# A change to a kernel

A Trainium2 kernel in raw Bass. Each change is traced through the code before it is run; then its result is given, and at the end why.

## The inputs

From the reference program:

~~~python
kernel_name = 'mk_vit_tower_cls_d4_tok_img768_r4_d547cc'
~~~

The reference program's inputs, by name, type and shape:

~~~text
x: float32 [8, 3, 128, 128]
cls_tok: float32 [1, 1, 192]
L0_tok_w_patch: float32 [768, 192]
L0_tok_b_patch: float32 [192]
L0_tok_g1: float32 [192]
L0_tok_beta1: float32 [192]
L0_tok_w_qkv: float32 [192, 2304]
L0_tok_w_out: float32 [768, 192]
L0_tok_b_out: float32 [192]
L0_tok_g2: float32 [192]
L0_tok_beta2: float32 [192]
L0_tok_w_ff1: float32 [192, 768]
L0_tok_b_ff1: float32 [768]
L0_tok_w_ff2: float32 [768, 192]
L0_tok_b_ff2: float32 [192]
L0_attn_Wq: float32 [192, 768]
L0_attn_Wk: float32 [192, 768]
L0_attn_Wv: float32 [192, 384]
L0_attn_Wg: float32 [192, 384]
L0_attn_Wo: float32 [384, 192]
L0_attn_gn_weight: float32 [384]
L0_attn_gn_bias: float32 [384]
L0_ffn_router_w: float32 [16, 192]
L0_ffn_w1: float32 [192, 3072]
L0_ffn_w2: float32 [3072, 192]
L1_attn_W_Q: float32 [12, 192, 64]
L1_attn_b_Q: float32 [12, 64]
L1_attn_W_K: float32 [12, 192, 64]
L1_attn_b_K: float32 [12, 64]
L1_attn_W_V: float32 [12, 192, 64]
L1_attn_b_V: float32 [12, 64]
L1_attn_W_O: float32 [12, 64, 192]
L1_attn_b_O: float32 [192]
L1_ffn_router_w: float32 [192, 8]
L1_ffn_w1: float32 [8, 192, 768]
L1_ffn_w2: float32 [8, 768, 192]
L2_attn_w_qkv: float32 [576, 192]
L2_attn_b_qkv: float32 [576]
L2_attn_w_proj: float32 [192, 192]
L2_attn_b_proj: float32 [192]
L2_ffn_fc1_w: float32 [768, 192]
L2_ffn_fc1_b: float32 [768]
L2_ffn_fc2_w: float32 [192, 768]
L2_ffn_fc2_b: float32 [192]
L2_ffn_gate_pair: float32 [6, 2, 192]
L2_ffn_atom_in_w: float32 [5, 768, 192]
L2_ffn_atom_in_b: float32 [5, 768]
L2_ffn_atom_out_w: float32 [5, 192, 768]
L2_ffn_atom_out_b: float32 [5, 192]
L2_ffn_balance_bias: float32 [6, 2]
L3_attn_w_q: float32 [8, 192, 96]
L3_attn_w_k: float32 [8, 192, 96]
L3_attn_w_v: float32 [8, 192, 96]
L3_attn_w_o: float32 [8, 96, 192]
L3_attn_rel_emb: float32 [8, 199, 96, 1]
L3_ffn_slots: float32 [64, 192]
L3_ffn_scale: float32 [64]
L3_ffn_fc1_weight: float32 [64, 192, 768]
L3_ffn_fc1_bias: float32 [64, 768]
L3_ffn_fc2_weight: float32 [64, 768, 192]
L3_ffn_fc2_bias: float32 [64, 192]
L3_ffn_norm_weight: float32 [192]
~~~

## The kernel

This version passes the check below. Parts that the changes do not touch are left out, as marked.

~~~python
from contextlib import ExitStack
import numpy as np
import concourse.bass as bass
from concourse import mybir
F32 = mybir.dt.float32
BF16 = mybir.dt.bfloat16
F32R = mybir.dt.float32r
I32 = mybir.dt.int32
ALU = mybir.AluOpType
ACT = mybir.ActivationFunctionType
AX = mybir.AxisListType
B = 8
PATCHES = 64
T = PATCHES + 1
N = B * T
HALF = N // 2
D = 192
KC, KP = 2, 96
MLP = 768
HC = MLP // 128
SLOTS = 64
EPS = 1e-5
WARM = 8
E0, E1, ATOMS, NCLS = 16, 8, 5, 6
# ... lines 25 to 27 left out
ENTRY_MOE0 = 1
ENTRY_MOE1 = ENTRY_MOE0 + 4
# ... lines 30 to 53 left out
    at, out = 0, {}
# ... lines 55 to 61 left out
        self.sem, self.base, self.total = sem, 0, 0
# ... lines 63 to 67 left out
    def at(self, n):
        assert 1 <= n <= self.total, (n, self.total)
        return self.sem, self.base + n
class Order:
    def __init__(self, sem):
        self.sem, self.n = sem, 0
# ... lines 74 to 83 left out
def halves(ap):
    return ap.rearrange("p (u n) -> p u n", u=2)
# ... lines 86 to 89 left out
    for _ in shape[1:-1]:
        ap = ap.unsqueeze(1)
    return ap.to_broadcast(list(shape))
def add_halves(e, dve, ready, added, bank, bias):
    for u in range(2):
        dve.wait_ge(*ready.at(u + 1))
# ... lines 96 to 101 left out
def norm_stage(e, gamma=None, beta=None, split=True):
# ... lines 103 to 111 left out
    e.split_ready = low
# ... lines 113 to 127 left out
        for _ in range(WARM):
# ... lines 129 to 155 left out
    def scalar(act):
# ... lines 157 to 164 left out
        for u in range(parts):
            act.wait_ge(*xn_ready.at(u + 1))
            act.activation(hi[:, :, u, :], xn[:, :, u, :], ACT.Copy).then_inc(high.sem, 1)
    e.add(tensor=tensor, vector=vector, scalar=scalar)
def project_stage(e, units, ready, first=None):
    n = len(units)
    ps_ready = e.sig["proj_ps"].take(n)
    by_act, by_dve = e.sig["proj_by_act"].take((n + 1) // 2), e.sig["proj_by_dve"].take(n // 2)
    e.projected = ([by_act.at((n + 1) // 2)] + ([by_dve.at(n // 2)] if n > 1 else []))
    def tensor(pe):
        def product(i, u):
            rows, parts, _, _ = units[i]
# ... lines 177 to 188 left out
        for i in range(n):
            if i >= 4:
                pe.wait_ge(*(by_dve if i % 2 else by_act).at((i - 4) // 2 + 1))
# ... lines 192 to 194 left out
    def scalar(act):
        for i in range(0, n, 2):
            rows, _, dst, bias = units[i]
            act.wait_ge(*ps_ready.at(i + 1))
            act.activation(halves(dst), e.ps[0:rows, 2 * (i % 4):2 * (i % 4) + 2, 0:HALF], ACT.Identity,
                           bias=0.0 if bias is None else bias).then_inc(by_act.sem, 1)
    def vector(dve):
        for i in range(1, n, 2):
            rows, _, dst, bias = units[i]
            dve.wait_ge(*ps_ready.at(i + 1))
            src = e.ps[0:rows, 2 * (i % 4):2 * (i % 4) + 2, 0:HALF]
            if bias is None:
                dve.tensor_copy(halves(dst), src).then_inc(by_dve.sem, 1)
            else:
                dve.tensor_scalar(halves(dst), src, bias, None, ALU.add).then_inc(by_dve.sem, 1)
    e.add(tensor=tensor, scalar=scalar, vector=vector)
def split_weights(e, weights, ready):
    n = len(weights)
    high_ready, low_ready = e.sig["ffn_up_hi"].take(n), e.sig["ffn_up_lo"].take(n)
    before = e.h_ready
# ... lines 215 to 220 left out
    def high(act, i):
        act.activation(part(e.down_high, i), weights[i], ACT.Copy).then_inc(high_ready.sem, 1)
    v.high = high
    def first_scalar(act):
        for r in list(ready) + list(before):
            act.wait_ge(*r)
        for i in range(3):
            high(act, i)
# ... lines 229 to 238 left out
    def products(pe, i, u, dst):
        wh, wl = part(e.down_high, i), part(e.down_low, i)
        for k in range(KC):
            xh, xl = e.xn_hi[:, k, u * HALF:(u + 1) * HALF], e.xn_lo[:, k, u * HALF:(u + 1) * HALF]
            for m, (w, x) in enumerate(((wh, xh), (wh, xl), (wl, xh))):
# ... lines 244 to 247 left out
    e.add(scalar=first_scalar)
    return v
def project_split_stage(e, v, units):
    n = len(units)
    split_ready = e.split_ready
    ps_ready = e.sig["proj_ps"].take(n)
    by_act, by_dve = e.sig["proj_by_act"].take((n + 1) // 2), e.sig["proj_by_dve"].take(n // 2)
    e.projected = [by_act.at((n + 1) // 2), by_dve.at(n // 2)]
    def banks(i):
        return e.ps[0:units[i][0], 2 * (i % 4):2 * (i % 4) + 2, 0:HALF]
    def tensor(pe):
        pe.wait_ge(*split_ready.at(1))
# ... lines 260 to 262 left out
        pe.wait_ge(*split_ready.at(2))
        for i in range(n):
            pe.wait_ge(*v.low_ready.at(i + 1))
            if i >= 4:
                pe.wait_ge(*(by_dve if i % 2 else by_act).at((i - 4) // 2 + 1))
# ... lines 268 to 270 left out
    def scalar(act):
        for i in range(n):
            act.wait_ge(*ps_ready.at(i + 1))
            if i % 2 == 0:
                act.activation(halves(units[i][1]), banks(i), ACT.Copy).then_inc(by_act.sem, 1)
            if i + 3 < n:
                v.high(act, i + 3)
    def vector(dve):
        for i in range(1, n, 2):
            dve.wait_ge(*ps_ready.at(i + 1))
            dve.tensor_copy(halves(units[i][1]), banks(i)).then_inc(by_dve.sem, 1)
    e.add(tensor=tensor, scalar=scalar, gpsimd=v.gpsimd, vector=vector)
def rotate_stage(e, v, units, perm, ready):
    n = len(units)
    split_ready = e.split_ready
# ... lines 286 to 291 left out
    xh, xl = e.hid_high, e.hid_low
    def swap(pe, i):
# ... lines 294 to 298 left out
        for u in range(2):
            for m, half in enumerate((xh, xl)):
                last = pe.matmul(e.ps[:, 4 + 2 * (i % 2) + u, 0:HALF], e.perm[:, :], halves(half[:, i % 2, :])[:, u, :],
                                 start=(m == 0), stop=(m == 1))
        last.then_inc(swapped.sem, 1)
    def tensor(pe):
        for r in ready:
            pe.wait_ge(*r)
        pe.wait_ge(*split_ready.at(1))
# ... lines 308 to 310 left out
        pe.wait_ge(*split_ready.at(2))
# ... lines 312 to 322 left out
    def scalar(act):
        for i in range(n):
# ... lines 325 to 328 left out
            bias = units[i][0]
            act.activation(halves(x[:, i % 2, :]), e.ps[:, 2 * (i % 2):2 * (i % 2) + 2, 0:HALF], ACT.Identity,
                           bias=0.0 if bias is None else bias).then_inc(x_sb.sem, 1)
            act.wait_ge(*x_sb.at(i + 1))
            act.activation(xh[:, i % 2, :], x[:, i % 2, :], ACT.Copy).then_inc(x_hi.sem, 1)
# ... lines 334 to 345 left out
    def vector(dve):
        dve.wait_ge(*ready[0])
        dve.tensor_copy(e.perm[:, :], perm).then_inc(perm_ready.sem, 1)
        def low(i):
            dve.wait_ge(*x_hi.at(i + 1))
            dve.tensor_tensor(xl[:, i % 2, :], x[:, i % 2, :], xh[:, i % 2, :], ALU.subtract).then_inc(x_lo.sem, 1)
# ... lines 352 to 366 left out
    e.add(tensor=tensor, scalar=scalar, gpsimd=gpsimd, vector=vector)
def attention_stage(e, kind, wv, ready, q_of, k_of, heads, dv, scale, t0=0, b_v=None, causal=None, bias=None,
# ... lines 369 to 399 left out
    def tensor(pe):
        def scores(b):
            if b == 0:
                for r in ready:
# ... lines 404 to 451 left out
    def scalar(act):
        def values(b):
# ... lines 454 to 458 left out
            act.activation(dst, src, ACT.Copy).then_inc(v_sb.sem, 1)
        def turned(b):
# ... lines 461 to 463 left out
            act.activation(pt[0:tn, b % 2, :, 0:hh * tn], e.ps[0:tn, 4:6, 0:hh * tn], ACT.Copy)\
# ... lines 465 to 482 left out
    def vector(dve):
        def before(b):
# ... lines 485 to 509 left out
            else:
                for par in range(2):
                    last = dve.scalar_tensor_tensor(out=z[0:tn, b % 2, par, 0:hh * tn], in0=src[:, par],
                                                    scalar=scale_in, in1=bias[:, par], op0=ALU.mult, op1=ALU.add)
# ... lines 514 to 545 left out
    e.add(tensor=tensor, scalar=scalar, gpsimd=gpsimd, vector=vector)
def out_stage(e, parts, ready, bias=None):
    ps_ready, added = e.sig["out_ps"].take(2), e.sig["h_ready"].take(2)
    def tensor(pe):
        for r in ready:
            pe.wait_ge(*r)
        for u in range(2):
            for j in range(KC):
                for c, (w, rhs) in enumerate(parts):
                    last = pe.matmul(e.ps[0:KP, 4 + 2 * j + u, 0:HALF], w(j), rhs(u),
                                     start=(c == 0), stop=(c == len(parts) - 1))
# ... lines 557 to 563 stand in the diff
    added = e.sig["h_ready"].take(1 if add else 2)
    gated = sig("gated") if expert_of else acted
    hid_hi, hid_lo = sig("hid_hi"), sig("hid_lo")
    up_hi, up_lo, down_hi, down_lo = sig("up_hi"), sig("up_lo"), sig("down_hi"), sig("down_lo")
    for i in range(entries):
        e.up_used.append(up_ps.at(HC * (i + 1)))
        e.down_used.append(down.at(HC * (i + 1)) if i < entries - 1 else out.at(2))
    split_ready = e.split_ready
    def up_w(c):
        w = e.w_up[:, (first + c // HC) % RING, :].rearrange("p (k n) -> p k n", k=KC)
        return w[:, :, 128 * (c % HC):128 * (c % HC) + 128]
    def down_w(c):
        return e.w_down[:, (first + c // HC) % RING, D * (c % HC):D * (c % HC) + D]
    def up_half(half, c):
        return half[0:KP, c % 3, :].rearrange("p (k n) -> p k n", k=KC)
    def down_half(half, c):
        return half[:, c % 4, :]
    def hid(c):
        return e.hid[:, c % 4, :]
    def load(eng, loaded, c):
# ... lines 584 to 598 stand in the diff
            wh, wl = down_half(e.down_high, c), down_half(e.down_low, c)
            for u in range(2):
                for j in range(KC):
                    hh, hl = halves(e.hid_high[:, c % 4, :])[:, u, :], halves(e.hid_low[:, c % 4, :])[:, u, :]
                    for m, (w, x) in enumerate(((wh, hh), (wh, hl), (wl, hh))):
                        last = pe.matmul(e.ps[0:KP, 4 + 2 * j + u, 0:HALF], w[:, KP * j:KP * j + KP], x,
                                         start=(c == 0 and m == 0), stop=(c == n - 1 and m == 2))
                if c == n - 1:
# ... lines 607 to 636 stand in the diff
                if c >= 4:
                    act.wait_ge(*down.at(c - 3))
                act.activation(halves(hid(c)), e.ps[:, 2 * (c % 2):2 * (c % 2) + 2, 0:HALF], func,
                               bias=0.0 if bias is None else bias[:, c:c + 1]).then_inc(acted.sem, 1)
            if c >= 1:
# ... lines 642 to 648 stand in the diff
                load(pool, e.up_loaded, c)
                pool.wait_ge(*up_hi.at(c + 1))
                pool.tensor_tensor(up_half(e.up_low, c), up_w(c), up_half(e.up_high, c), ALU.subtract).then_inc(up_lo.sem, 1)
            if c >= 1:
                load(pool, e.down_loaded, c - 1)
# ... lines 654 to 656 left out
    def vector(dve):
        def high_down(c):
            load(dve, e.down_loaded, c)
# ... lines 660 to 663 left out
        for c in range(n + 1):
            if c < n and expert_of:
                dve.wait_ge(*acted.at(c + 1))
                dve.tensor_tensor(hid(c), hid(c), e.gates[:, expert_of(c), :], ALU.mult).then_inc(gated.sem, 1)
            if c >= 1:
                dve.wait_ge(*gated.at(c))
# ... lines 670 to 674 left out
            if beside:
                beside(dve, c)
        if add is not None:
            dve.wait_ge(*out.at(2))
# ... lines 679 to 684 stand in the diff
    lg_ps, z_ready, p_ready = e.sig["rt_ps"].take(1), e.sig["att_z"].take(1), e.sig["att_p"].take(1)
    g_ready = e.sig["rt_g"].take(1)
    turned, hi_ready, lo_ready = e.sig["rt_turned"].take(1), e.sig["rt_hi"].take(1), e.sig["rt_lo"].take(1)
    rep_ps = e.sig["rt_rep_ps"].take(experts)
    by_act, by_dve = e.sig["rt_rep_act"].take(experts // 2), e.sig["rt_rep_dve"].take(experts // 2)
    e.gated = [by_act.at(experts // 2), by_dve.at(experts // 2)]
    xn_ready = e.xn_ready
    p, m8, left, sm = e.rt_p, e.rt_m8, e.rt_left, e.rt_sum
# ... lines 693 to 699 stand in the diff
        pe.wait_ge(*xn_ready)
        for b in range(B):
            for k in range(KC):
                last = pe.matmul(lg[:, b, :], e.xn[:, k, b * T:(b + 1) * T],
                                 router[0:KP, k * experts:(k + 1) * experts], start=(k == 0), stop=(k == KC - 1))
        last.then_inc(lg_ps.sem, 1)
        pe.wait_ge(*g_ready.at(1))
        for b in range(B):
            last = pe.matmul(e.ps[0:experts, 6 + b // 4, (b % 4) * T:(b % 4 + 1) * T], pv[:, b, :],
                             e.ident[0:T, 0:T], start=True, stop=True)
# ... lines 710 to 721 stand in the diff
    def scalar(act):
        act.wait_ge(*z_ready.at(1))
# ... lines 724 to 730 stand in the diff
        e.dve_order.settle(dve, dve.tensor_reduce(sm[:, :], lg, AX.X, ALU.max))
        dve.tensor_tensor(pv, lg, bc(sm[:, :]), ALU.subtract).then_inc(z_ready.sem, 1)
        dve.wait_ge(*p_ready.at(1))
        for b in range(B):
# ... lines 735 to 747 left out
        src = e.ps[0:experts, 6:8, 0:HALF]
        dve.tensor_copy(halves(gt[0]), src).then_inc(hi_ready.sem, 1)
        dve.wait_ge(*hi_ready.at(1))
        dve.tensor_tensor(halves(gt[1]), src, halves(gt[0]), ALU.subtract)\
# ... lines 752 to 758 stand in the diff
    e = Env()
    e.scratch = scratch
    with ExitStack() as ctx:
        def sb(name, shape, dt=F32):
# ... lines 763 to 773 left out
        def field(name, rows=128):
            at, n = res_at[name]
            return res[0:rows, at:at + n]
# ... lines 777 to 779 left out
        e.field, e.packed = field, packed
        e.ones, e.ident = field("ones"), field("ident")
        w_up = sb("w_up", [128, RING, KC * MLP])
        e.w_up = w_up[0:KP, :, :]
        e.w_down = sb("w_down", [128, RING, HC * D])
# ... lines 785 to 788 left out
        e.up_high, = over(("up_high", [KP, 3, KC * 128]))
        e.xc = sb("xc", [KP, KC, N])
        e.up_low, = over(("up_low", [KP, 3, KC * 128]))
# ... lines 792 to 798 left out
        _, e.xn_hi, e.xn_lo = over(("hidden", [128, 4, N]), ("xn_high", [KP, KC, N]), ("xn_low", [KP, KC, N]))
        work = sb("work", [128, 4680])
        e.work = work
        def part_of(buf):
            def part(at, rows, shape):
# ... lines 804 to 807 left out
                return buf[0:rows, at:at + n].rearrange(f"p ({names}) -> p {names}",
                                                        **{f"d{i}": s for i, s in enumerate(shape)})
# ... lines 810 to 821 left out
        e.one_hot = sb("one_hot", [E0, E0], F32R)
        e.zf = sb("zero_fill", [T, 2, 390])
        e.mx, e.rs = sb("row_max", [T, 2, 6]), sb("row_sum", [T, 2, 2, 6])
        e.rt_p, e.rt_left = sb("rt_p", [T, B, E0]), sb("rt_left", [T, B, E0])
# ... lines 826 to 831 left out
        e.ps = ctx.enter_context(nc.psum_tensor("ps", [128, 8, 512], F32))
# ... lines 833 to 845 left out
        e.up_loaded = [sem(f"up_loaded{i}") for i in range(RING)]
# ... lines 847 to 849 left out
        def add(**k):
            for name, f in k.items():
                progs[name].append(f)
        e.add = add
        e.a = a
        e.nc = nc
        e.sem = sem
        e.sb = sb
        stages = ALL_STAGES[:LAST]
        def first_scalar(act):
            act.wait_ge(e.res_loaded, 16)
            act.wait_ge(e.pack_loaded[0], 16)
            act.dma_start(pack_buf[1][:, 0:pack_at["ret"][1]], a["pack_ret"]).then_inc(e.pack_loaded[1], 16)
        def first_vector(dve):
            e.dve_order.settle(dve, dve.memset(e.eps[:, :], EPS))
            dve.wait_ge(e.res_loaded, 16)
            dve.tensor_copy(e.one_hot[:, :], e.ident[0:E0, 0:E0])
        def first_tensor(pe):
            pe.wait_ge(e.res_loaded, 16)
        def first_gpsimd(pool):
            pool.wait_ge(e.res_loaded, 16)
        add(scalar=first_scalar, vector=first_vector, tensor=first_tensor, gpsimd=first_gpsimd)
# ... lines 872 to 879 left out
        def _(sp):
# ... lines 881 to 887 left out
            for i in range(len(e.up_used)):
                if i >= RING:
                    sp.wait_ge(*e.up_used[i - RING])
                sp.dma_start(e.w_up[:, i % RING, :], a["ffn_up"][i]).then_inc(e.up_loaded[i % RING], 16)
# ... lines 892 to 903 left out
        def _(pe):
# ... lines 905 to 907 left out
        def _(act):
# ... lines 909 to 911 left out
        def _(dve):
# ... lines 913 to 915 left out
        def _(pool):
# ... lines 917 to 926 left out
    e.add(scalar=scalar)
def kc(ap, width):
    return lambda k, lo=0, hi=width: ap[:, k * width + lo:k * width + hi]
def xn_rhs(e, k):
    return lambda u: halves(e.xn[:, k, :])[:, u, :]
# ... lines 932 to 937 left out
def stage_embed(e):
    w = e.packed("tok", "w_patch").rearrange("p (c n) -> p c n", c=6)
    units = [(KP, [(w[:, c, KP * j:KP * j + KP], (lambda u, c=c: halves(e.oT[:, c, :])[:, u, :])) for c in range(6)],
              e.h[:, j, :], e.field("b_patch", KP)[:, j:j + 1]) for j in range(KC)]
    project_stage(e, units, [(e.x_loaded, 16), (e.patch_w_loaded, 16)])
    e.h_ready, e.h_half = e.projected, None
def stage_tok_attn(e):
# ... lines 945 to 947 left out
    norm_stage(e, e.field("g1"), e.field("beta1"))
# ... lines 949 to 953 left out
    out_stage(e, [((lambda j, c=c: wo[:, c, KP * j:KP * j + KP]), (lambda u, c=c: halves(e.oT[:, c, :])[:, u, :]))
                  for c in range(6)], [e.attended], e.field("tok_b_out"))
def stage_tok_ffn(e):
    freed = e.h_ready
    norm_stage(e, e.field("g2"), e.field("beta2"))
    load_pack(e, "rope", freed)
    def add(dve, added):
        for j in range(KC):
            last = dve.scalar_tensor_tensor(
                out=halves(e.h[:, j, :]), in0=e.ps[0:KP, 4 + 2 * j:6 + 2 * j, 0:HALF],
                scalar=e.field("tok_b_ff2")[0:KP, j:j + 1], in1=halves(e.h[:, j, :]), op0=ALU.add, op1=ALU.add)
        e.dve_order.settle(dve, last)
        hv = e.h[:, :, :].rearrange("p k (b t) -> p k b t", t=T)
        dve.tensor_copy(hv[:, :, :, 0], e.field("cls", KP).unsqueeze(2).to_broadcast([KP, KC, B]))\
           .then_inc(added.sem, 1)
    ffn_stage(e, ENTRY_TOK, 1, ACT.Gelu, e.field("tok_b_ff1"), add=add)
def stage_retention(e):
# ... lines 971 to 998 left out
    def vector(dve):
# ... lines 1000 to 1010 left out
        for c in range(C3):
            last = dve.tensor_scalar(o[:, c, :], o[:, c, :], e.field("gn_w")[:, c:c + 1], e.field("gn_b")[:, c:c + 1],
# ... lines 1013 to 1016 left out
    def tensor(pe):
        for i in range(2):
            pe.wait_ge(*sums_ready.at(i + 1))
            pe.matmul(e.ps[:, 6 + i, 0:G], e.field("group_ones"), sums[:, i, :], start=True, stop=True)\
              .then_inc(mean_ps.sem, 1)
    def scalar(act):
# ... lines 1023 to 1025 left out
        act.activation(mean[:, :], e.ps[:, 7, 0:G], ACT.Sqrt, bias=e.eps[:, :], scale=1.0 / (64 * T))\
# ... lines 1027 to 1030 left out
    e.add(tensor=tensor, scalar=scalar, vector=vector)
    wo = pk("wo").rearrange("p (c n) -> p c n", c=3)
    out_stage(e, [((lambda j, c=c: wo[:, c, KP * j:KP * j + KP]), (lambda u, c=c: halves(e.oT[:, c, :])[:, u, :]))
# ... lines 1034 to 1037 left out
            p, x, t = key
            return e.big[x // 8][p, x % 8, t]
    return G()
def stage_moe0(e):
    freed = e.h_ready
# ... lines 1043 to 1051 stand in the diff
    v = split_weights(e, [pk(n, KP).rearrange("p (k n) -> p k n", k=KC)[:, :, 128 * c:128 * c + 128]
                          for n in ("wq", "wk") for c in range(6)], [loaded])
    norm_stage(e)
    wv = kc(pk("wv", KP), 768)
    rotate_stage(e, v, [(e.field(bn)[:, c:c + 1], pk("cos"), pk("sin"), dst[:, c, :])
# ... lines 1057 to 1061 left out
    out_stage(e, [((lambda j, c=c: wo[:, c, KP * j:KP * j + KP]), (lambda u, c=c: halves(e.oT[:, c, :])[:, u, :]))
                  for c in range(6)], [e.attended], e.field("b_o"))
# ... lines 1064 to 1074 left out
        act.dma_start(e.hankel.rearrange("p (h n) -> p h n", n=T),
                      bass.AP(e.scratch.tensor, 0, [[1, T], [2 * T - 1, 8], [1, T]])).then_inc(e.hankel_loaded, 16)
    return sums, write, read
def stage_moe1(e):
    freed = e.h_ready
# ... lines 1080 to 1086 stand in the diff
        if c >= 8:
# ... lines 1088 to 1094 stand in the diff
PADC = 3
def quant_weights(e):
    W = e.packed("quant", "w_qkv").rearrange("p (c n) -> p c n", c=9)
    WP = e.packed("quant", "w_proj", KP).rearrange("p (j n) -> p j n", j=KC)
    spare = e.pack_buf[1]
    at = [e.pack_at["quant"][1]]
# ... lines 1101 to 1110 left out
    v.ready = e.sig["q_wint"].take(1)
    groups = [(W[:, c, :], v.sw[:, c:c + 1], isw[:, c:c + 1], v.w_int[:, D * c:D * c + D]) for c in range(9)] + \
        [(WP[:, j, :], v.swp[:, j:j + 1], iswp[:, j:j + 1], v.wp_int[:, 384 * j:384 * j + 384]) for j in range(KC)]
    def step(dve, n):
# ... lines 1115 to 1125 left out
        last = dve.tensor_scalar(w_int, w, ROUND, QMAX, ALU.subtract, ALU.min)
        if n == len(groups) - 1:
            last.then_inc(v.ready.sem, 1)
    v.step = step
    return v
def stage_quant(e):
    dve_do = lambda dve, ins: e.dve_order.settle(dve, ins)
    v = e.quant
    w_int, wT, wp_int, wpT, ident16, wint_ready = v.w_int, v.wT, v.wp_int, v.wpT, v.ident16, v.ready
# ... lines 1135 to 1145 left out
    s_att, negx0, x15, invx0, tmpi, half = col1(53), col1(54), col1(55), col1(56), col1(57), col1(58)
# ... lines 1147 to 1169 left out
    def w_scalar(act):
        act.wait_ge(*wT_ps.at(1))
        for b in range(3):
            n = min(1024, 2 * 9 * 128 - 1024 * b)
            act.activation(wT[:, 1024 * b:1024 * b + n], ps16(4 + b)[0:KP, 0:n], ACT.Copy)
        act.wait_ge(*wT_ps.at(2))
        act.activation(wpT, ps16(7)[:, 0:PADC * D], ACT.Copy).then_inc(wT_sb.sem, 1)
    norm_stage(e, split=False)
    x_ready = e.xn_ready
    e.add(tensor=w_tensor, scalar=w_scalar)
    e.add(scalar=e.bias_read)
# ... lines 1181 to 1185 left out
    def x_vector(dve):
# ... lines 1187 to 1197 left out
        dve_do(dve, dve.tensor_tensor(bint, bint, e.field("b_qkv"), ALU.mult))
        dve_do(dve, dve.tensor_scalar(bint, bint, ROUND, ROUND, ALU.add, ALU.subtract))
        dve.tensor_copy(half, s_x).then_inc(bint_ready.sem, 1)
    bint_ready = e.sig["q_bint"].take(1)
    e.add(vector=x_vector, gpsimd=peak_gpsimd(1))
# ... lines 1203 to 1219 left out
    def proj_scalar(act):
        act.wait_ge(*bint_ready.at(1))
        for c in range(C):
            act.wait_ge(*proj_ps.at(c + 1))
            act.activation(halves(raw(c)), e.ps[:, 2 * (c % 4):2 * (c % 4) + 2, 0:HALF], ACT.Identity,
                           bias=bint[:, c:c + 1]).then_inc(proj_sb.sem, 1)
# ... lines 1226 to 1256 left out
    def r_scalar(act):
        act.wait_ge(*ratio_ready.at(1))
        for c in range(0, C, 2):
            act.activation(raw(c), raw(c), ACT.Identity, bias=round_col, scale=ratio[:, c:c + 1])\
               .then_inc(biased.sem, 1)
    e.add(tensor=proj_tensor, scalar=proj_scalar)
    e.add(vector=r_vector, scalar=r_scalar, gpsimd=peak_gpsimd(2))
    sg = {n: e.sig["q_" + n].take(B) for n in
          "s_ps x half f2 t q pw e e16 eT_ps eT_sb v_ps v_sb o_ps o_sb".split()}
# ... lines 1266 to 1268 left out
    def bufs(b):
        x, y, i1, i2 = work[4 * (b % 2):4 * (b % 2) + 4]
        return x, y, i1.bitcast(I32), i2.bitcast(I32)
    e16 = e.zf[:, 0, :].bitcast(BF16)
# ... lines 1273 to 1277 left out
    def tensor(pe):
# ... lines 1279 to 1294 left out
        def outputs(b):
            pe.wait_ge(*sg["e16"].at(b + 1))
            if b >= 1:
                pe.wait_ge(*sg["eT_sb"].at(b))
            for i in range(12):
                last = pe.transpose(ps16(5)[0:T, 66 * i:66 * i + T], e16[:, T * i:T * i + T], ident16[0:T, 0:T])
# ... lines 1301 to 1318 left out
    def scalar(act):
        def values(b):
# ... lines 1321 to 1323 left out
            act.activation(v16[:, 384 * (b % 2):384 * (b % 2) + 384], ps16(4)[0:T, 0:384], ACT.Copy)\
# ... lines 1325 to 1328 left out
        for b in range(B):
# ... lines 1330 to 1332 left out
            act.activation(e16, bufs(b)[2], ACT.Copy).then_inc(sg["e16"].sem, 1)
# ... lines 1334 to 1336 left out
            act.activation(eT.rearrange("p (i n) -> p i n", i=12),
                           ps16(5)[0:T, 0:792].rearrange("p (i n) -> p i n", i=12)[:, :, 0:T], ACT.Copy)\
               .then_inc(sg["eT_sb"].sem, 1)
            act.wait_ge(*sg["o_ps"].at(b + 1))
            act.activation(ctx[:, :, b * T:b * T + T], e.ps[:, 6, 0:PADC * T].rearrange("p (c n) -> p c n", c=PADC),
                           ACT.Copy).then_inc(sg["o_sb"].sem, 1)
            if b + 2 < B:
                values(b + 2)
    def gpsimd(pool):
        def sixteenth(b):
# ... lines 1347 to 1353 stand in the diff
            pool.tensor_tensor(i2, i1, i2, ALU.subtract).then_inc(sg["t"].sem, 1)
        def power(b):
            _, _, i1, i2 = bufs(b)
            pool.wait_ge(*sg["q"].at(b + 1))
            pool.wait_ge(*sg["t"].at(b + 1))
            pool.tensor_scalar(i2, i1, -2.0 ** 23, 142 * 2.0 ** 23, ALU.mult, ALU.add).then_inc(sg["pw"].sem, 1)
# ... lines 1360 to 1364 left out
    def vector(dve):
        mark, until = e.dve_order.mark, lambda n: e.dve_order.until(dve, n)
        scores_of = e.ps[0:T, 0:4, 0:PADC * T].rearrange("p g (c n) -> p g c n", c=PADC)
        def peak_of(b):
            dve.wait_ge(*sg["s_ps"].at(b + 1))
            return mark(dve.tensor_reduce(rmx, scores_of, AX.X, ALU.max))
# ... lines 1371 to 1389 stand in the diff
                peak_done = peak_of(b + 1)
            until(step)
            step = mark(dve.tensor_scalar(y, y, x15[0:T, :], 0.5, ALU.max, ALU.mult))
            if more:
# ... lines 1394 to 1401 stand in the diff
            dve.wait_ge(*sg["pw"].at(b + 1))
            dve_do(dve, dve.scalar_tensor_tensor(out=x, in0=x, scalar=negx0[0:T, :], in1=i2.bitcast(F32), op0=ALU.add,
                                                 op1=ALU.mult))
            dve_do(dve, dve.tensor_reduce(rsm, heads3(x), AX.X, ALU.add))
# ... lines 1406 to 1410 left out
            dve.tensor_scalar(i1, y, -0.5, 2.0 ** -17, ALU.add, ALU.add).then_inc(sg["e"].sem, 1)
    e.add(tensor=tensor, scalar=scalar, gpsimd=gpsimd, vector=vector)
    c16_ready = e.sig["q_c16"].take(1)
    def c_vector(dve):
# ... lines 1415 to 1426 left out
        dve_do(dve, dve.tensor_tensor(bint_p, bint_p, e.field("b_proj", KP), ALU.mult))
        dve_do(dve, dve.tensor_scalar(bint_p, bint_p, ROUND, ROUND, ALU.add, ALU.subtract))
        dve.wait_ge(*out_ps.at(1))
        for j in range(KC):
            last = dve.tensor_scalar(halves(e.xc[:, j, :]), e.ps[0:KP, 2 * j:2 * j + 2, 0:HALF],
# ... lines 1432 to 1443 left out
    e.add(vector=c_vector, gpsimd=peak_gpsimd(3), tensor=c_tensor)
    e.h_ready, e.h_half = [added.at(1)], None
    e.pack_b_free = e.h_ready
def stage_routes(e):
    norm_stage(e)
    x_ready = e.xn_ready
    R = 2
# ... lines 1451 to 1455 left out
    gw = e.field("gate_pair", KP).rearrange("p (k r n) -> p k r n", k=KC, r=R)
    gw2 = part(2000, KP, [KC, R * NCLS])
    lens = part(2030, 128, [NC_TOK + R * NCLS])
    lg = part(2100, 128, [R, NCLS, B])
    m = part(2200, 128, [NCLS, B])
    gate = part(2300, 128, [R, NCLS, B])
    H = [part(2400 + 288 * r, 128, [HC, NCLS, B]) for r in range(R)]
    pre = [part(3000 + 288 * i, 128, [HC, NCLS, B]) for i in range(2)]
# ... lines 1464 to 1474 left out
    def g_scalar(act):
# ... lines 1476 to 1478 left out
        act.activation(lg, lg, ACT.Exp).then_inc(p_ready.sem, 1)
# ... lines 1480 to 1488 left out
    def gate_vector(dve):
# ... lines 1490 to 1494 left out
        bal = e.field("balance").rearrange("p (r n) -> p r n", r=R).unsqueeze(3).to_broadcast([128, R, NCLS, B])
        do(dve, dve.tensor_tensor(lg, e.ps[:, 2, 0:96].rearrange("p (r n b) -> p r n b", r=R, b=B), cn, ALU.mult))
        do(dve, dve.tensor_tensor(lg, lg, wn, ALU.mult))
        do(dve, dve.tensor_tensor(lg, lg, bal, ALU.add))
        do(dve, dve.tensor_tensor(m, lg[:, 0], lg[:, 1], ALU.max))
        both = lambda ap: ap.unsqueeze(1).to_broadcast([128, R, NCLS, B])
        dve.tensor_tensor(lg, lg, both(m), ALU.subtract).then_inc(z_ready.sem, 1)
        dve.wait_ge(*p_ready.at(1))
        do(dve, dve.tensor_tensor(m, lg[:, 0], lg[:, 1], ALU.add))
        do(dve, dve.reciprocal(m, m))
        do(dve, dve.tensor_tensor(lg, lg, both(m), ALU.mult))
        do(dve, dve.tensor_tensor(gate[:, 0], lg[:, 0], lg[:, 1], ALU.is_ge))
        do(dve, dve.tensor_scalar(gate[:, 1], gate[:, 0], -1.0, 1.0, ALU.mult, ALU.add))
        do(dve, dve.tensor_tensor(gate, gate, lg, ALU.mult))
    e.add(vector=g_vector)
    def add_patches(dve, added):
        for j in range(KC):
            for u in range(2):
                hp = e.h[:, j, u * HALF:(u + 1) * HALF].rearrange("p (b t) -> p b t", t=T)[:, :, NCLS:]
                last = dve.scalar_tensor_tensor(
                    out=hp, in0=e.ps[0:KP, 4 + 2 * j + u, 0:HALF].rearrange("p (b t) -> p b t", t=T)[:, :, NCLS:],
                    scalar=e.field("fc2_b", KP)[:, j:j + 1], in1=hp, op0=ALU.add, op1=ALU.add)
        last.then_inc(added.sem, 1)
    ffn_stage(e, ENTRY_FC, 1, ACT.Gelu, e.field("fc1_b"), add=add_patches)
    e.add(tensor=g_tensor, scalar=g_scalar, vector=gate_vector)
    up, pre_ready, acted = e.sig["a_up"].take(ATOMS), e.sig["a_pre"].take(ATOMS), e.sig["a_act"].take(ATOMS)
    down, added = e.sig["a_down"].take(ATOMS), e.sig["h_ready"].take(1)
    e.up_used += [up.at(a + 1) for a in range(ATOMS)]
# ... lines 1523 to 1527 left out
    def tensor(pe):
        for a in range(ATOMS):
            entry = ENTRY_ATOM + a
            pe.wait_ge(e.up_loaded[entry % RING], 16 * (entry // RING + 1))
# ... lines 1532 to 1534 left out
            for c in range(HC):
# ... lines 1536 to 1538 left out
            last.then_inc(up.sem, 1)
        pe.wait_ge(*acted.at(ATOMS))
        for a in range(ATOMS):
            entry = ENTRY_ATOM + a
            pe.wait_ge(e.down_loaded[entry % RING], 16 * (entry // RING + 1))
            w = e.w_down[:, entry % RING, :].rearrange("p (c n) -> p c n", c=HC)
            route = 1 if a < 3 else 0
            for c in range(HC):
                last = pe.matmul(e.ps[0:NC_TOK, (4 + a) % 8, 0:D],
                                 H[route][:, c].rearrange("p n b -> p (n b)"), w[:, c, :], start=(c == 0), stop=(c == HC - 1))
# ... lines 1549 to 1558 left out
    def scalar(act):
        for a in range(ATOMS):
            act.wait_ge(*pre_ready.at(a + 1))
            route = 0 if a < 3 else 1
            act.activation(H[route][:, :, classes(a), :], pre[a % 2][:, :, classes(a), :], ACT.Gelu)\
               .then_inc(acted.sem, 1)
        for a in range(ATOMS):
            act.wait_ge(*down.at(a + 1))
            act.activation(rows[:, a * D:a * D + D], e.ps[0:NC_TOK, (4 + a) % 8, 0:D],
                           ACT.Copy).then_inc(rows_sb.sem, 1)
    def vector(dve):
        bias = e.field("atom_in_b").rearrange("p (a c) -> p a c", a=ATOMS)
        for a in range(ATOMS):
            dve.wait_ge(*up.at(a + 1))
            if a >= 2:
                dve.wait_ge(*acted.at(a - 1))
            dve.tensor_tensor(pre[a % 2].rearrange("p c n b -> p c (n b)"),
                              e.ps[:, a % 2, 0:HC * NC_TOK].rearrange("p (c n) -> p c n", c=HC),
                              bias[:, a].unsqueeze(2).to_broadcast([128, HC, NC_TOK]), ALU.add)\
               .then_inc(pre_ready.sem, 1)
        dve.wait_ge(*turned.at(1))
        ob = e.field("atom_out_b", KP).rearrange("p (r k n) -> p r k n", r=R, k=KC)
# ... lines 1581 to 1587 left out
    e.add(tensor=tensor, scalar=scalar, vector=vector)
    e.h_ready, e.h_half = [added.at(1)], None
def stage_rel_attn(e):
    bias = e.zf[0:T, :, 0:4 * T]
    flipped, bias_sb = e.sig["rb_flip"].take(1), e.sig["rb_sb"].take(1)
    h_before = e.h_ready
    def b_vector(dve):
        dve.wait_ge(*flipped.at(1))
        for u in range(2):
            for par in range(2):
                last = dve.tensor_copy(bias[:, par, 2 * u * T:2 * u * T + 2 * T].rearrange("p (h n) -> p h n", n=T),
# ... lines 1599 to 1609 left out
    e.add(vector=b_vector, tensor=b_tensor)
# ... lines 1611 to 1616 left out
    attention_stage(e, "biased", lambda k, g: wv(k, 384 * g, 384 * g + 384), e.projected,
                    attn_qk(e.qT, 96), attn_qk(e.kT, 96), 8, 96, 96 ** -0.5, bias=bias)
    wo = e.packed("rel", "wo", 96).rearrange("p (h n) -> p h n", h=8)
    out_stage(e, [((lambda j, c=c: wo[:, c, KP * j:KP * j + KP]), (lambda u, c=c: halves(e.oT[0:96, c, :])[:, u, :]))
                  for c in range(8)], [e.attended])
def stage_slots(e):
# ... lines 1623 to 1642 left out
    def ones_sum(pe, src, bank):
        for u in range(2):
            for k in range(KC):
                last = pe.matmul(e.ps[0:KP, bank + u, 0:HALF], e.ones[0:KP, 0:KP], halves(src[:, k, :])[:, u, :],
                                 start=(k == 0), stop=(k == KC - 1))
        return last
    def tensor(pe):
# ... lines 1650 to 1659 left out
        for u in range(2):
            for k in range(KC):
                pe.matmul(e.ps[0:S, u, 0:HALF], slT[:, k, :], halves(tok[:, k, :])[:, u, :],
# ... lines 1663 to 1686 left out
    def scalar(act):
# ... lines 1688 to 1690 left out
        for k in range(KC):
            last = act.activation(e.sq[:, k, :], e.xn[:, k, :], ACT.Square, scale=e.field("norm_w", KP)[:, k:k + 1])
# ... lines 1693 to 1695 left out
        act.activation(halves(e.std[:, :]), e.ps[0:KP, 2:4, 0:HALF], ACT.Sqrt).then_inc(s["l_n"].sem, 1)
        act.wait_ge(*s["ms_ps"].at(1))
        act.activation(halves(rms), e.ps[0:KP, 0:2, 0:HALF], ACT.Sqrt, bias=e.eps[0:KP, :], scale=1.0 / D)\
# ... lines 1699 to 1702 left out
    def vector(dve):
        slots = e.field("slots", S)
# ... lines 1705 to 1709 left out
        dve.tensor_scalar(sl[:, :], slots, sn[:, 1:2], e.field("slot_scale", S), ALU.mult, ALU.mult)\
# ... lines 1711 to 1719 left out
        for dst, scale, ready in ((tok, e.std[:, :], "tok"), (xr, rms, "xr")):
            if ready == "xr":
                do(dve, dve.reciprocal(rms, rms))
            for k in range(KC):
                last = dve.scalar_tensor_tensor(out=dst[:, k, :], in0=e.xn[:, k, :],
                                                scalar=e.field("norm_w", KP)[:, k:k + 1], in1=scale,
                                                op0=ALU.mult, op1=ALU.mult)
            last.then_inc(s[ready].sem, 1)
# ... lines 1728 to 1751 left out
        for half in range(2):
# ... lines 1753 to 1755 left out
    e.add(tensor=tensor, scalar=scalar, vector=vector)
    GS = 4
# ... lines 1758 to 1777 left out
    def slot_gpsimd(pool):
# ... lines 1779 to 1784 left out
        def body(i, final):
            for v in range(2):
# ... lines 1787 to 1791 left out
                for half in range(2):
                    rows = slice(64 * half, 64 * half + 64)
                    pool.wait_ge(sig["stat"].sem, 3 * g + half + 1)
# ... lines 1795 to 1799 left out
    def slot_tensor(pe):
        def up(i, v, p):
            g = 2 * i + v
            if p == 0:
                pe.wait_ge(sig["stat"].sem, 3 * g + 3)
                since(pe, sig["h"], g - 1)
            pe.wait_ge(e.slot_loaded[4 * v + p], 16 * (i + 1))
            w = place[4 * v + p].rearrange("p (m n) -> p m n", m=3)
            for m, part in enumerate((2 * p, 2 * p + 1, GS + p)):
                for n in range(2):
                    last = pe.matmul(e.ps[0:GR, 2 * v + n, 0:384], stat[:, v, part, :], w[:, m, 384 * n:384 * n + 384],
                                     start=(p == 0 and m == 0), stop=(p == 1 and m == 2))
            last.then_inc(sig["up"].sem, 1)
# ... lines 1813 to 1840 left out
        def body(i, final):
            for v in range(2):
                nxt = (i, 1) if v == 0 else (i + 1, 0)
                more = v == 0 or not final
# ... lines 1845 to 1858 left out
    def slot_scalar(act):
        def body(i, final):
            for v in range(2):
                g = 2 * i + v
                act.wait_ge(sig["up"].sem, 2 * g + 2)
                since(act, sig["turn1"], g - 1)
                act.activation(hrow[:, v].rearrange("p (n m) -> p n m", n=2), e.ps[0:GR, 2 * v:2 * v + 2, 0:384],
                               ACT.Copy).then_inc(sig["h"].sem, 1)
# ... lines 1867 to 1873 left out
    def slot_vector(dve):
        def out(i, v):
            g = 2 * i + v
            dve.wait_ge(sig["turn2"].sem, g + 1)
            bias = b2[:, :, bass.ds(g * GS, GS)].unsqueeze(3).to_broadcast([KP, KC, GS, B])
# ... lines 1879 to 1881 left out
        def body(i, final):
            for v in range(2):
# ... lines 1884 to 1886 left out
                bias = b1[:, :, bass.ds(g * GS, GS)].unsqueeze(3).to_broadcast([128, HC, GS, B])
# ... lines 1888 to 1899 left out
    def slot_sync(sp):
# ... lines 1901 to 1912 left out
        with sp.Fori(0, GROUPS // 2 - 1) as i:
            for v in range(2):
                for p in range(4):
                    n = 4 * v + p
                    sp.wait_ge(sig["up" if p < 2 else "down"].sem, 2 * (2 * i + v) + p % 2 + 1)
                    sp.dma_start(place[n], e.a["slot_w"][8 * (i + 1) + n]).then_inc(e.slot_loaded[n], 16)
    e.add(gpsimd=slot_gpsimd, tensor=slot_tensor, scalar=slot_scalar, vector=slot_vector, sync=slot_sync)
# ... lines 1920 to 1942 left out
    e.add(tensor=o_tensor, vector=o_vector)
# ... lines 1944 to 1954 left out
    at, n = offsets(fields)
# ... lines 1956 to 1963 left out
def constant_tables():
    f = np.float32
    pos = np.arange(T, dtype=f)
    half = 64
# ... lines 1968 to 1991 left out
def host_layout(i):
# ... lines 1993 to 2010 left out
    a["resident"] = pack_fields(RESIDENT, dict(
# ... lines 2012 to 2017 left out
        router0=rows(i["L0_ffn_router_w"].T), b_q=col(i["L1_attn_b_Q"][:, rope].reshape(-1), 128),
        b_k=col(i["L1_attn_b_K"][:, rope].reshape(-1), 128), b_o=col(i["L1_attn_b_O"], KP),
        router1=rows(i["L1_ffn_router_w"]), b_qkv=col(padded_b.reshape(-1), 128),
# ... lines 2021 to 2058 left out
    up = np.concatenate([top, w1[:, :, 128:].reshape(SLOTS // 2, 128, MLP)], axis=2)
# ... lines 2060 to 2075 left out
~~~

## The check

Each version is built for the chip and then run in the instruction-level simulator with its race detector on. The run must end, and the outputs must be finite and agree with the reference within bounds. A version can fail by a data race, a semaphore race, a deadlock, NaN or inf, wrong values, a read of memory that it has not written, or a refusal by the build. The simulator fills memory that was never written with NaN and refuses most reads of bytes that still belong to an earlier tile.

## Change 1, to the kernel above

~~~diff
--- before.py
+++ after.py
@@ -557,7 +557,7 @@
             last.then_inc(ps_ready.sem, 1)
     e.add(tensor=tensor, vector=lambda dve: add_halves(e, dve, ps_ready, added, 4, bias))
     e.h_ready, e.h_half = [added.at(2)], [added.at(1)]
-def ffn_stage(e, first, entries, func, bias=None, out_bias=None, expert_of=None, ready=(), add=None, beside=None):
+def ffn_stage(e, first, entries, func, bias=None, out_bias=None, expert_of=None, add=None, beside=None, router=None):
     n = entries * HC
     sig = lambda name, count=n: e.sig["ffn_" + name].take(count)
     up_ps, acted, down, out = sig("up"), sig("act"), sig("down", n - 1), sig("out", 2)
@@ -584,15 +584,23 @@
         if c % HC == 0:
             entry = first + c // HC
             eng.wait_ge(loaded[entry % RING], 16 * (entry // RING + 1))
+    def up(pe, c, u):
+        wh, wl = up_half(e.up_high, c), up_half(e.up_low, c)
+        for k in range(KC):
+            xh, xl = e.xn_hi[:, k, u * HALF:(u + 1) * HALF], e.xn_lo[:, k, u * HALF:(u + 1) * HALF]
+            for m, (w, x) in enumerate(((wh, xh), (wh, xl), (wl, xh))):
+                last = pe.matmul(e.ps[:, 2 * (c % 2) + u, 0:HALF], w[:, k, :], x,
+                                 start=(k == 0 and m == 0), stop=(k == KC - 1 and m == 2))
+        return last
+    def first_tensor(pe):
+        for u in range(2):
+            pe.wait_ge(*split_ready.at(u + 1))
+            for c in range(2):
+                pe.wait_ge(*up_lo.at(c + 1))
+                last = up(pe, c, u)
+                if u == 1:
+                    last.then_inc(up_ps.sem, 1)
     def tensor(pe):
-        def up(c, u):
-            wh, wl = up_half(e.up_high, c), up_half(e.up_low, c)
-            for k in range(KC):
-                xh, xl = e.xn_hi[:, k, u * HALF:(u + 1) * HALF], e.xn_lo[:, k, u * HALF:(u + 1) * HALF]
-                for m, (w, x) in enumerate(((wh, xh), (wh, xl), (wl, xh))):
-                    last = pe.matmul(e.ps[:, 2 * (c % 2) + u, 0:HALF], w[:, k, :], x,
-                                     start=(k == 0 and m == 0), stop=(k == KC - 1 and m == 2))
-            return last
         def dn(c):
             pe.wait_ge(*down_lo.at(c + 1))
             pe.wait_ge(*hid_lo.at(c + 1))
@@ -607,30 +615,24 @@
                     last.then_inc(out.sem, 1)
             if c < n - 1:
                 last.then_inc(down.sem, 1)
-        for r in ready:
+        for r in (e.gated if expert_of else ()):
             pe.wait_ge(*r)
-        for u in range(2):
-            pe.wait_ge(*split_ready.at(u + 1))
-            for c in range(2):
-                pe.wait_ge(*up_lo.at(c + 1))
-                last = up(c, u)
-                if u == 1:
-                    last.then_inc(up_ps.sem, 1)
         for c in range(2, n + 2):
             if c < n:
                 pe.wait_ge(*up_lo.at(c + 1))
                 pe.wait_ge(*acted.at(c - 1))
-                up(c, 0)
-                up(c, 1).then_inc(up_ps.sem, 1)
+                up(pe, c, 0)
+                up(pe, c, 1).then_inc(up_ps.sem, 1)
             dn(c - 2)
+    def high_up(act, c):
+        load(act, e.up_loaded, c)
+        if c >= 3:
+            act.wait_ge(*up_ps.at(c - 2))
+        act.activation(up_half(e.up_high, c), up_w(c), ACT.Copy).then_inc(up_hi.sem, 1)
+    def first_scalar(act):
+        for c in range(min(3, n)):
+            high_up(act, c)
     def scalar(act):
-        def high_up(c):
-            load(act, e.up_loaded, c)
-            if c >= 3:
-                act.wait_ge(*up_ps.at(c - 2))
-            act.activation(up_half(e.up_high, c), up_w(c), ACT.Copy).then_inc(up_hi.sem, 1)
-        for c in range(min(3, n)):
-            high_up(c)
         for c in range(n + 1):
             if c < n:
                 act.wait_ge(*up_ps.at(c + 1))
@@ -642,7 +644,7 @@
                 act.wait_ge(*gated.at(c))
                 act.activation(e.hid_high[:, (c - 1) % 4, :], hid(c - 1), ACT.Copy).then_inc(hid_hi.sem, 1)
             if c + 3 < n:
-                high_up(c + 3)
+                high_up(act, c + 3)
     def gpsimd(pool):
         for c in range(n + 1):
             if c < n:
@@ -679,6 +681,9 @@
             add(dve, added)
         else:
             add_halves(e, dve, out, added, 4, out_bias)
+    e.add(tensor=first_tensor, scalar=first_scalar)
+    if router:
+        router()
     e.add(tensor=tensor, scalar=scalar, gpsimd=gpsimd, vector=vector)
     e.h_ready, e.h_half = ([added.at(1)], None) if add else ([added.at(2)], [added.at(1)])
 def router_stage(e, router, experts, topk):
@@ -693,7 +698,7 @@
     gt = [t[0:experts, 0, :] for t in (e.hid_high, e.hid_low)]
     pv = p[:, :, 0:experts]
     lv = left[:, :, 0:experts]
-    lg = e.ps[0:T, 0, 0:B * experts].rearrange("p (b x) -> p b x", b=B)
+    lg = e.ps[0:T, 4, 0:B * experts].rearrange("p (b x) -> p b x", b=B)
     def bc(ap):
         return ap.unsqueeze(2).to_broadcast([T, B, experts])
     def tensor(pe):
@@ -710,12 +715,12 @@
         last.then_inc(turned.sem, 1)
         pe.wait_ge(*lo_ready.at(1))
         for x in range(experts):
-            if x >= 4:
-                pe.wait_ge(*(by_dve if x % 2 else by_act).at((x - 4) // 2 + 1))
+            if x >= 2:
+                pe.wait_ge(*(by_dve if x % 2 else by_act).at(x // 2))
             one = e.one_hot[0:experts, x:x + 1].to_broadcast([experts, 128])
             for u in range(2):
                 for part in range(2):
-                    last = pe.matmul(e.ps[:, 2 * (x % 4) + u, 0:HALF], one,
+                    last = pe.matmul(e.ps[:, 4 + 2 * (x % 2) + u, 0:HALF], one,
                                      halves(gt[part])[:, u, :],
                                      start=(part == 0), stop=(part == 1))
             last.then_inc(rep_ps.sem, 1)
@@ -724,7 +729,7 @@
         act.activation(pv, pv, ACT.Exp).then_inc(p_ready.sem, 1)
         for x in range(0, experts, 2):
             act.wait_ge(*rep_ps.at(x + 1))
-            act.activation(halves(e.gates[:, x, :]), e.ps[:, 2 * (x % 4):2 * (x % 4) + 2, 0:HALF], ACT.Copy)\
+            act.activation(halves(e.gates[:, x, :]), e.ps[:, 4 + 2 * (x % 2):6 + 2 * (x % 2), 0:HALF], ACT.Copy)\
                .then_inc(by_act.sem, 1)
     def vector(dve):
         dve.wait_ge(*lg_ps.at(1))
@@ -752,7 +757,7 @@
            .then_inc(lo_ready.sem, 1)
         for x in range(1, experts, 2):
             dve.wait_ge(*rep_ps.at(x + 1))
-            dve.tensor_copy(halves(e.gates[:, x, :]), e.ps[:, 2 * (x % 4):2 * (x % 4) + 2, 0:HALF])\
+            dve.tensor_copy(halves(e.gates[:, x, :]), e.ps[:, 4 + 2 * (x % 2):6 + 2 * (x % 2), 0:HALF])\
                .then_inc(by_dve.sem, 1)
     e.add(tensor=tensor, scalar=scalar, vector=vector)
 def build(nc, a, scratch, out):
@@ -1043,9 +1048,9 @@
     norm_stage(e)
     load_pack(e, "quant", freed)
     e.gates = gates_view(e)
-    router_stage(e, e.field("router0"), E0, 8)
     owner = [x for x, w in enumerate(WIDTHS0) for _ in range(w // 128)]
-    ffn_stage(e, ENTRY_MOE0, 4, ACT.Gelu_apprx_tanh, expert_of=lambda c: owner[c], ready=e.gated)
+    ffn_stage(e, ENTRY_MOE0, 4, ACT.Gelu_apprx_tanh, expert_of=lambda c: owner[c],
+              router=lambda: router_stage(e, e.field("router0"), E0, 8))
 def stage_rope_attn(e):
     pk = lambda n, rows=128: e.packed("rope", n, rows)
     loaded = (e.pack_loaded[0], 32)
@@ -1080,7 +1085,6 @@
     norm_stage(e)
     load_pack(e, "rel", freed)
     e.gates = gates_view(e)
-    router_stage(e, e.field("router1"), E1, 2)
     e.quant = quant_weights(e)
     bias_sums, bias_write, e.bias_read = rel_bias(e)
     def beside(dve, c):
@@ -1088,7 +1092,8 @@
             e.quant.step(dve, c - 8)
         if c == 30:
             bias_sums(dve)
-    ffn_stage(e, ENTRY_MOE1, E1, ACT.Gelu, expert_of=lambda c: c // HC, ready=e.gated, beside=beside)
+    ffn_stage(e, ENTRY_MOE1, E1, ACT.Gelu, expert_of=lambda c: c // HC, beside=beside,
+              router=lambda: router_stage(e, e.field("router1"), E1, 2))
     e.add(scalar=bias_write)
 QMAX, EPS_Q = 127.0, 1.1920929e-07
 ROUND = 1.5 * 2.0 ** 23
@@ -1347,7 +1352,8 @@
             x, _, i1, i2 = bufs(b)
             pool.wait_ge(*sg["x"].at(b + 1))
             if b >= 2:
-                pool.wait_ge(*sg["e"].at(b - 1))
+                pool.wait_ge(*sg["e16"].at(b - 1))
+            pool.tensor_scalar(i1, x, 0.5, -0.25, ALU.mult, ALU.add).then_inc(sg["half"].sem, 1)
             pool.tensor_scalar(i2, x, 1.0 / 16, -15.0 / 32, ALU.mult, ALU.add).then_inc(sg["f2"].sem, 1)
             pool.wait_ge(*sg["f2"].at(b + 1))
             pool.wait_ge(*sg["half"].at(b + 1))
@@ -1371,19 +1377,12 @@
         def centre(b, peak_done):
             until(peak_done)
             dve.tensor_tensor(heads3(bufs(b)[0]), scores_of, bc(rmx), ALU.subtract).then_inc(sg["x"].sem, 1)
-        def half_of(b):
-            x, _, i1, _ = bufs(b)
-            dve.wait_ge(*sg["x"].at(b + 1))
-            if b >= 2:
-                dve.wait_ge(*sg["e16"].at(b - 1))
-            dve.tensor_scalar(i1, x, 0.5, -0.25, ALU.mult, ALU.add).then_inc(sg["half"].sem, 1)
         dve.wait_ge(*q16_ready.at(1))
         centre(0, peak_of(0))
-        half_of(0)
         for b in range(B):
             more = b + 1 < B
             x, y, i1, i2 = bufs(b)
-            dve.wait_ge(*sg["half"].at(b + 1))
+            dve.wait_ge(*sg["x"].at(b + 1))
             dve.wait_ge(*sg["t"].at(b + 1))
             step = mark(dve.tensor_tensor(y, x, i2, ALU.add))
             if more:
@@ -1394,8 +1393,6 @@
                 centre(b + 1, peak_done)
             until(step)
             dve.tensor_scalar(i1, y, invx0[0:T, :], -0.5, ALU.mult, ALU.add).then_inc(sg["q"].sem, 1)
-            if more:
-                half_of(b + 1)
             dve.wait_ge(*sg["q"].at(b + 1))
             dve_do(dve, dve.scalar_tensor_tensor(out=x, in0=i1, scalar=half_negx0[0:T, :], in1=y, op0=ALU.mult,
                                                  op1=ALU.add))
~~~

### Trace

1. The diff, hunk by hunk.
 - `ffn_stage` signature: `ready` goes, `router` comes.
 - `up` is hoisted. `first_tensor` does up chunks 0 and 1 (banks 0-3, waits `split_ready`, `up_lo`, increments `up_ps`).
 - `tensor` now waits on `e.gated if expert_of else ()` and then starts at c = 2.
 - `high_up` is hoisted. `first_scalar` does chunks 0-2.
 - The adds become first parts, then `router()`, then the rest.
 - Router logits move from bank 0 to bank 4. Replicas move from banks 0-7 (x % 4) to banks 4-7 (x % 2), with a reuse wait from x = 2.
 - `stage_moe0` and `stage_moe1` pass `router=` in place of an earlier call plus `ready=e.gated`.
 - In the quant attention, the `half` instruction moves from DVE to Pool, a Pool wait becomes `e16`, and a DVE wait becomes `x`.

2. Router banks. Does the ring of two hold? x = 2 waits `by_act.at(1)` (x = 0 evacuated), x = 3 waits `by_dve.at(1)` (x = 1), and x = 15 waits `by_dve.at(7)`, the seventh odd x, which is 13. Logits in bank 4 are read by DVE before `z_ready`. The PE reaches replica 0 only after `lo_ready`, which DVE raises later. Replica 1 overwrites banks 6-7, whose readers `src` are finished by `lo_ready`. Banks 0-3 belong to up chunks 0 and 1 throughout. The bank plan is consistent.

3. Does the early part stall? `first_tensor` needs `up_lo` 1 and 2. Pool makes them at c = 0 and c = 1, and at c = 1 the up half precedes `if c >= 1:` with its down part. Those need `up_hi` 1 and 2 from `first_scalar`, whose chunks 0-2 skip the `c >= 3` wait. Nothing here depends on the router, so the early part can finish.

4. Gates read by DVE at c = 0 and 1, where up no longer follows the gate wait. Gate 0 is written by ACT, and `acted` 1 comes later on the same ACT queue, which the Trainium skill's PSUM page calls strict FIFO. Gate 1 is DVE's own write; DVE later waits `rep_ps.at(4)`, which the PE raises after waiting `by_dve.at(1)` for x = 3, so the write has been observed. The `gt` rows in `hid_high` are overwritten only after `gated` 1, which follows DVE's wait for `rep_ps` 16 in moe0. No fault appears there.

5. The gate wait itself. The old call passed `ready=e.gated` as an argument, so the list was fixed while that stage was described. The new line sits inside `def tensor(pe)`: `for r in (e.gated if expert_of else ()):`. When is that expression evaluated? `add` is
 `for name, f in k.items(): progs[name].append(f)`,
 so it stores the function without calling it. The engine bodies `def _(pe):` come after the stages are described; their loop lines are left out, but a stored function cannot run inside `add`.

6. What is `e.gated` by then? `router_stage` assigns `e.gated = [by_act.at(experts // 2), by_dve.at(experts // 2)]` when called, once from `stage_moe0` and again from `stage_moe1`, on the same `e`. The neighbouring code copies such fields to locals (`split_ready = e.split_ready`, `xn_ready = e.xn_ready`), while this field is read late. So both FFN tensor functions read the list from moe1.

7. Numbers. moe0 takes `experts // 2` = 8 from `rt_rep_act` and 8 from `rt_rep_dve`. moe1 takes 4 of each. `at` returns `self.sem, self.base + n`. With the base at the earlier total of 8, moe1's `at(4)` is 12 on both semaphores. The body of `take` is left out, but `base` and `total` in the printed class serve this cumulative count, and the waits across stages need it.

8. Run moe0 on the PE. `first_tensor` finishes with `up_ps` at 2 for the stage. The router raises 16 replicas, so `rt_rep_act` = 8 and `rt_rep_dve` = 8. Then `tensor` waits `rt_rep_act >= 12`. The four missing increments come from moe1's router on ACT, each after `rep_ps` that moe1's PE code raises. That PE code lies behind this wait on the same in-order stream.

9. Can the other engines get around it? ACT finishes chunks 0 and 1 (`acted` 2), then needs `up_ps` 3, which the PE never issues. DVE needs `acted` 3, and later `out.at(2)` for the residual add, also from the PE. Every engine ends waiting on the PE, which waits on a later stage. Should `take` hand out a different semaphore each time, the wait would still be for moe1's increments, which lie behind the same PE wait. The cycle holds on every schedule.

10. Quant attention. Pool writes `i1` after `x` and after `e16.at(b - 1)`, ACT's last read of that buffer two trips earlier; that also implies the `e` increment the old wait named, if ACT's copy follows `e` (its wait line is left out). `t` follows Pool's wait on `half`, so DVE's wait on `t` covers the dropped `half` wait before it rewrites `i1`. The operands are SBUF work buffers (`bufs(b)`), so Pool touches no PSUM. No fault here.

11. Weighing: the bank rearrangement, the early chunks and the quant move all hold in the printed lines. The late read of `e.gated` makes the PE in moe0 wait for 12 where only 8 can arrive, on every schedule. A hang in the first mixture stage is the forecast, reached before any output can be compared.

Verdict before the run: it deadlocks (chance of passing: 4 in 100).

### Result

The version deadlocked.

~~~text
DeadlockException: Deadlock detected!
simulate(): machine quiescent with 14 timeline(s) still parked — deadlock:
  Core 0: ACT waits for PE, PE waits for ACT.
  The program has branches, so an instruction said to be still to come may never run.
  Core 0: ACT is stuck at I-6572 (Activation, kernel.py:641): ffn_up (Sem132) is 8 and must be >= 9. PE I-1652 (Matmult, kernel.py:592) would add 1, but comes 13 instructions after I-1639, where PE is stuck; 75 more instructions would add to it.
  Core 0: PE is stuck at I-1639 (EventSemaphore, ju
~~~

## Trying a fix

Steps 5 to 8 found this. ACT's `ffn_up` at 8 is six counts from `stage_tok_ffn` plus moe0's early two; it needs 9. PE's own line is cut at I-1639, likely the `e.gated` wait. A repair must fix that list per stage, after `router()`.

~~~diff
--- before.py
+++ after.py
@@ -616,5 +616,5 @@
             if c < n - 1:
                 last.then_inc(down.sem, 1)
-        for r in (e.gated if expert_of else ()):
+        for r in gates_ready:
             pe.wait_ge(*r)
         for c in range(2, n + 2):
@@ -685,4 +685,5 @@
     if router:
         router()
+    gates_ready = e.gated if expert_of else ()
     e.add(tensor=tensor, scalar=scalar, gpsimd=gpsimd, vector=vector)
     e.h_ready, e.h_half = ([added.at(1)], None) if add else ([added.at(2)], [added.at(1)])
~~~

Each call of `ffn_stage` now holds its own router's list, so moe0 waits for 8 and 8, which the router code ahead of it on every queue supplies. No count or buffer changes. The remaining risk is a fault the hang hid: the earlier `high_up` writes or the quant move may meet an alias or a reader in left-out lines. The printed waits show none, so a pass is likely. Chance of passing: 88 in 100.

The patched version passed the check.

The run confirms that each stage's own gate list ends the hang; the patched version was not run on a chip. It cures the fault and adds no order beyond the stage's own counts. The early chunks, bank plan and quant move stay, though no run tested them alone. The forecast's "on every queue" is too wide: `e.add(tensor=tensor, scalar=scalar, vector=vector)` puts router code on three. Its "Each call" is too wide as well: the two calls of `ffn_stage` without `expert_of` hold `()`. The forecast also leaned on left-out lines for aliases.

## Why change 1 failed

The rule comes from the code: `progs[name].append(f)` stores a function, so a field named inside it is read when the stored function runs. Before the change the argument `ready=e.gated` protected these lines, since it was evaluated while its own stage was being described.

A chip would hang as well: the Trainium skill's page on debugging hangs lists unsatisfiable semaphore waits as a cause (not run).

The trace in hindsight. Steps 5 to 8 decided it, and they hold. The count of `ffn_up` can be checked over the whole program: the four FFN stages give 6 + 24 + 48 + 6 = 84, so 76 remain after 8, which is I-1652 and the "75 more".

Step 7 rested on the left-out body of `take`, and step 5 on left-out emission loops; the 8 and the 9 agree with cumulative counting. Step 10 rested on a left-out ACT wait. The patched version keeps the bank plan and the quant move and passed, which settles those doubts for the simulator only.

To carry over. When a stored engine function reads a shared field, a wait list or any other value, check whether that field is reassigned before the function runs.
